# A change to a kernel

A Trainium2 kernel in raw Bass for eight cores. Each change is traced through the code before it is run; then its result is given, and at the end why.

## The inputs

From the reference program:

~~~python
kernel_name = 'mk_sandwich_d1_jaxref_1024_4cd6b0'
def setup_inputs(seed: int = 0):
    np.random.seed(seed)
    _w = jnp.asarray
    def _L0_attn_setup():
        import jax, jax.numpy as jnp
        import numpy as np
        B, N, QD = (4, 4096, 1024)
        HEADS, DIM_HEAD = (8, 64)
        HID = HEADS * DIM_HEAD
        SCALE = DIM_HEAD ** (-0.5)
        key = jax.random.key(seed)
        ks = jax.random.split(key, 6)
        s_in = 1.0 / np.sqrt(QD)
        s_h = 1.0 / np.sqrt(HID)
        return {'x': jax.random.normal(ks[0], (B, N, QD), dtype=jnp.float32), 'Wq': jax.random.uniform(ks[1], (QD, HID), jnp.float32, -s_in, s_in), 'Wk': jax.random.uniform(ks[2], (QD, HID), jnp.float32, -s_in, s_in), 'Wv': jax.random.uniform(ks[3], (QD, HID), jnp.float32, -s_in, s_in), 'Wo': jax.random.uniform(ks[4], (HID, QD), jnp.float32, -s_h, s_h), 'bo': jax.random.uniform(ks[5], (QD,), jnp.float32, -s_h, s_h)}
    _L0_attn_in = _L0_attn_setup()
    def _L0_ffn_setup():
        import jax, jax.numpy as jnp
        import numpy as np
        TOP_K = 2
        key = jax.random.key(seed)
        ks = jax.random.split(key, 8)
        B, S, D = (2, 2048, 1024)
        N_r, N_s = (16, 2)
        u = jax.random.normal(ks[0], (B, S, D), dtype=jnp.float32)
        centroids = jax.random.normal(ks[1], (N_r, D), dtype=jnp.float32)
        expert_biases = jnp.zeros((N_r,), dtype=jnp.float32)
        Wr = jax.random.normal(ks[2], (N_r, D, D), dtype=jnp.float32) * (1.0 / np.sqrt(D))
        br = jax.random.normal(ks[3], (N_r, D), dtype=jnp.float32) * 0.01
        Ws = jax.random.normal(ks[4], (N_s, D, D), dtype=jnp.float32) * (1.0 / np.sqrt(D))
        bs = jax.random.normal(ks[5], (N_s, D), dtype=jnp.float32) * 0.01
        return {'u': u, 'centroids': centroids, 'expert_biases': expert_biases, 'Wr': Wr, 'br': br, 'Ws': Ws, 'bs': bs}
    _L0_ffn_in = _L0_ffn_setup()
    _d = {
        "L0_attn_x": _L0_attn_in["x"],
        "L0_attn_Wq": _L0_attn_in["Wq"],
        "L0_attn_Wk": _L0_attn_in["Wk"],
        "L0_attn_Wv": _L0_attn_in["Wv"],
        "L0_attn_Wo": _L0_attn_in["Wo"],
        "L0_attn_bo": _L0_attn_in["bo"],
        "L0_ffn_centroids": _L0_ffn_in["centroids"],
        "L0_ffn_expert_biases": _L0_ffn_in["expert_biases"],
        "L0_ffn_Wr": _L0_ffn_in["Wr"],
        "L0_ffn_br": _L0_ffn_in["br"],
        "L0_ffn_Ws": _L0_ffn_in["Ws"],
        "L0_ffn_bs": _L0_ffn_in["bs"],
    }
    _x0 = _d["L0_attn_x"]
    _d["L0_attn_x"] = jax.random.normal(jax.random.fold_in(jax.random.key(seed), 1), (8, 4096, 1024), dtype=_x0.dtype)
    del _x0
    return _d
~~~

## The kernel

This version passes the check below. Parts that the changes do not touch are left out, as marked.

~~~python
from contextlib import contextmanager
import numpy as np
import ml_dtypes
import concourse.bass as bass
import concourse.mybir as mybir
from concourse.bass_utils import run_bass_kernel_spmd
F32 = mybir.dt.float32
BF16 = mybir.dt.bfloat16
U32 = mybir.dt.uint32
I32 = mybir.dt.int32
AF = mybir.ActivationFunctionType
ALU = mybir.AluOpType
AX = mybir.AxisListType
N_CORES = 8
NTOK = 4096
D = 1024
P = 128
NT = NTOK // P
# ... lines 19 to 23 left out
NE = 16
NSH = 2
EPS = 1e-5
CAP = NTOK // P
SURE = 2 * NTOK // P
NSLOT = 2 * NTOK // P + NE - 1
# ... lines 30 to 35 stand in the diff
WSZ = 8 * D
HALF = WSZ // 2
class Queues:
    def __init__(self):
        self.lists = {k: [] for k in "PVAGS"}
        self.count = {}
        self.token = {}
        self.sem = {}
        self.seen = {}
        self.now = None
    def own(self, eng, fn):
        self.lists[eng].append((fn, None, 0))
    def put(self, eng, key, fn, chan=None, n=1):
        chan, step = (chan, 16 * n) if chan else (eng, 1)
        self.count[chan] = self.count.get(chan, 0) + step
        assert key not in self.token, key
        self.token[key] = (chan, self.count[chan])
        self.lists[eng].append((fn, chan, step))
    def wait(self, e, *key):
        chan, value = self.token[key]
        mark = (self.now, chan)
        if self.seen.get(mark, 0) < value:
            self.seen[mark] = value
            e.wait_ge(self.sem[chan], value)
    def emit(self, eng, e):
        self.now = eng
        for fn, chan, step in self.lists[eng]:
# ... lines 63 to 65 left out
            if chan != eng:
                for one in done:
                    one.then_inc(self.sem[chan], 16)
            else:
                if done is not None:
                    done.then_inc(self.sem[chan], 1)
@contextmanager
def from_table(nc, e, prefix, tab, row, cols):
    first = nc.next_id()
    regs = [e.alloc_register(f"row{row}_{c}_{first}") for c, _ in cols]
    for reg, (c, _) in zip(regs, cols):
        e.reg_load(reg, tab[row:row + 1, c:c + 1])
    yield [(reg, e.snap(reg, donate=True).with_bounds(min_val=0, max_val=m)) for reg, (_, m) in zip(regs, cols)]
    for reg in regs:
        e.free_register(reg)
    for n in range(first, nc.next_id()):
        try:
            tmp = nc.lookup_reg(f"{prefix}_tmp_{n}")
        except ValueError:
            continue
        e.free_register(bass.RegisterHandle(name=tmp.name, engine=tmp.engine))
def build_nc():
    nc = bass.Bass("TRN2", target_bir_lowering=False)
    def ext(name, shape, dt=F32):
        return nc.dram_tensor(name, shape, dt, kind="ExternalInput").ap()
# ... lines 91 to 98 left out
    wr = ext("wr", [NE, P, WSZ])
    ws = ext("ws", [NSH, P, WSZ])
# ... lines 101 to 107 stand in the diff
    wbf = internal("wbf", [NE + 1, P, WSZ], BF16)
    xd = internal("xd", [NE * NTOK, D], BF16)
    yr = internal("yr", [NSLOT * P, D], F32)
    gtd = internal("gtd", [NE + NSH, NTOK], BF16)
    size = 212736
    base, _ = nc.bump_sbuf(size, "left", align_bytes=128)
    AT = nc.alloc_sbuf_tensor_at
    def at(name, shape, dt, off):
        return AT(name, shape, dt, offset=base + off)
    XH = 0
    WB = 131072
# ... lines 119 to 122 left out
    def const(name, shape, dt):
        n = int(np.prod(shape[1:])) * (2 if dt == BF16 else 4)
        t = at(name, shape, dt, cur[0])
        cur[0] += (n + 31) // 32 * 32
        return t
    sq = const("sq", [P, 4 * P], BF16)
    eye = sq[:, 0:P]
    upper = sq[:, P:2 * P]
    ones = sq[:, 2 * P:3 * P]
# ... lines 132 to 144 stand in the diff
    gate = const("gate", [P, 2 * NT], F32)
    cA = const("cA", [P, NT], F32)
    nm2 = const("nm2", [P, NT], F32)
# ... lines 148 to 155 stand in the diff
    rs = [const(f"rs{i}", [P, 4], F32) for i in range(2)]
# ... lines 157 to 168 left out
    s4 = const("s4", [P, 64], F32)
    mx = const("mx", [P, 32], F32)
# ... lines 171 to 183 left out
    TM = (cur[0] + 127) // 128 * 128
# ... lines 185 to 211 left out
    ub = [at(f"ub{i}", [P, D], BF16, (WB + 16384 if i < 8 else TM + 4096 - 16384) + i * 2048) for i in range(NU)]
    uT = [at(f"uT{i}", [P, D], BF16, TM + i * 2048) for i in range(2)]
# ... lines 214 to 227 stand in the diff
    brx = at("brx", [NE + NSH, D], BF16, RO)
    assert TM + 17408 <= size, (TM, size)
# ... lines 230 to 237 left out
    Q = Queues()
    put, wait = Q.put, Q.wait
# ... lines 240 to 255 left out
    def setup():
# ... lines 257 to 265 left out
        put("G", ("wk",), lambda e: (wait(e, "X", 0), [e.dma_start(out=wkb[:], in_=wk[:])])[-1], "d_wk")
        put("G", ("wv",), lambda e: (wait(e, "X", 3), [e.dma_start(out=wvb[:], in_=wv[:])])[-1], "d_wv")
        put("G", ("wq",), lambda e: (wait(e, "wk"), [e.dma_start(out=wqb[:], in_=wq[:])])[-1], "d_wq")
# ... lines 269 to 279 left out
    def X(t):
        def f(e):
            if t >= RES + 4:
                wait(e, "H", t - 4)
            if t >= 8:
                wait(e, "X", t - 8)
# ... lines 286 to 289 left out
    def ST(t):
        g, i = divmod(t, 4)
        def f(e):
            wait(e, "X", t)
# ... lines 294 to 315 left out
        def f(e):
            wait(e, "RS", g)
            if t >= 2:
                wait(e, "TH", t - 2)
            return e.tensor_scalar(hb[t % 2][:], xt(t)[:], ag[g % 2][:, 2 * i:2 * i + 1],
                                   rs[g % 2][:, i:i + 1], ALU.subtract, ALU.mult)
        put("V", ("H", t), f)
    def TH(t):
        key = ("TH", t)
# ... lines 325 to 337 left out
        def f(e):
            wait(e, "TH", t)
            if g >= 2:
                wait(e, "Q", 4 * (g - 2) + 3)
            o = hT[g % 2][:].rearrange("p (k n) -> p k n", k=8)[:, :, i * P:(i + 1) * P]
            return e.copy(o, pT[rT.bank(("TH", t))][:].rearrange("p (k n) -> p k n", k=8))
        put("A", ("EH", t), f)
    def K(g, c):
        key = ("K", g, c)
# ... lines 347 to 391 left out
        def f(e):
            wait(e, "TK", g, 3)
            if g >= 1:
                wait(e, "E", g - 1)
            return e.copy(ek[h][:], pK[h])
# ... lines 397 to 399 left out
        key = ("V", t)
# ... lines 401 to 412 left out
        def f(e):
            wait(e, "V", t)
            if t >= 4:
                wait(e, "E", t // 4 - 1)
            return e.copy(vb[t % 4][:], pm[rM.bank(("V", t))])
        put("A", ("EV", t), f)
    def E(g):
        key = ("E", g)
# ... lines 421 to 435 left out
        def f(e):
            wait(e, "DK", g)
            wait(e, "EU", g - 1)
            return e.activation(alk[:], dmk[:], AF.Exp)
# ... lines 440 to 465 left out
        key = ("Q", t)
# ... lines 467 to 491 left out
        def f(e):
            wait(e, "QS", t)
            if t >= 2:
                wait(e, "QN", t - 2)
            return e.activation(qe[t % 2][:], qs[t % 2][:], AF.Exp)
        put("A", ("QE", t), f)
    def QR(t):
        def f(e):
            wait(e, "QE", t)
            if t >= 2:
                wait(e, "QN", t - 2)
            e.tensor_reduce(qsm[t % 2][:].rearrange("p (h o) -> p h o", o=1), heads(qe[t % 2][:]), AX.X, ALU.add)
            e.drain()
            return e.reciprocal(rq[t % 2][:], qsm[t % 2][:])
        put("V", ("QR", t), f)
    def QN(t):
        def f(e):
            wait(e, "QR", t)
            if t >= 2:
                wait(e, "TQ", t - 2)
            return e.tensor_tensor(heads(qn[t % 2][:]), heads(qe[t % 2][:]), over(rq[t % 2][:]), ALU.mult)
        put("G", ("QN", t), f)
    def TQ(t):
        key = ("TQ", t)
        rT.take(key, ("EQ", t))
        def f(e):
            wait(e, "QN", t)
            rT.free(e, key)
            for c in range(4):
                m = e.transpose(pT[rT.bank(key)][:, c * P:(c + 1) * P], qn[t % 2][:, c * P:(c + 1) * P], eye)
            return m
        put("P", key, f)
    def EQ(t):
        def f(e):
            wait(e, "TQ", t)
            return e.copy(qT[t][:], pT[rT.bank(("TQ", t))][:, 0:512])
# ... lines 528 to 551 left out
        def f(e):
            if q >= 4:
                wait(e, "PS", q - 4)
            return [e.dma_start(out=stg[q % 4][:], in_=wr[n][:, c])]
# ... lines 556 to 558 left out
        def f(e):
            wait(e, "PL", q)
            return [e.dma_start(out=wbf[n][:, c], in_=stg[q % 4][:])]
# ... lines 562 to 565 left out
    def first_pass():
# ... lines 567 to 573 left out
        for g in range(NG):
# ... lines 575 to 629 left out
            V(t[1])
# ... lines 631 to 647 stand in the diff
            EV(t[2])
            EK(g, 0)
            EK(g, 1)
# ... lines 651 to 672 stand in the diff
            QS(t[1])
            QR(t[0])
# ... lines 675 to 685 stand in the diff
                TC()
# ... lines 687 to 714 left out
    def TC():
        key = ("TC",)
        rT.take(key, ("EC",))
        def tc(e):
            wait(e, "EU", NG - 1)
# ... lines 720 to 724 left out
        put("V", ("EC",), lambda e: (wait(e, "TC"), e.tensor_copy(ctxT[:], pT[rT.bank(key)][:, 0:512]))[-1])
# ... lines 726 to 767 left out
    def X2(t):
        def f(e):
            wait(e, "Q", NT - 1)
# ... lines 771 to 806 left out
        def f(e):
            wait(e, "S1", t)
            if t >= 2:
                wait(e, "Y", t - 2)
            e.activation(lv[t % 2][:, 0:1], ag[t % 2][:, 1:2], AF.Ln, bias=epsc[:])
            e.drain()
            return e.activation(rs[t % 2][:, 0:1], lv[t % 2][:, 0:1], AF.Exp, scale=-0.5)
# ... lines 814 to 844 left out
        def f(e):
            wait(e, "SQ", t)
            if t % 2:
                return e.tensor_scalar(un(t)[:], xh[t][:], nm2[:, t:t + 1], rs2[:, t:t + 1], ALU.add, ALU.mult)
            e.drain()
            return e.activation(un(t)[:], xh[t][:], AF.Identity, bias=nr2[:, t:t + 1], scale=rs2[:, t:t + 1])
        put("V" if t % 2 else "A", ("U", t), f)
    def TU(t):
        key = ("TU", t)
        rT.take(key, ("EU2", t))
        def f(e):
            wait(e, "U", t)
            rT.free(e, key)
            for k in range(8):
                m = e.transpose(pT[rT.bank(key)][:, k * P:(k + 1) * P], un(t)[:, k * P:(k + 1) * P], eye)
            return m
        put("P", key, f)
    def EU2(t):
        def f(e):
            wait(e, "TU", t)
            if t >= 2:
                wait(e, "SC", t - 2)
            return e.copy(uT[t % 2][:], pT[rT.bank(("TU", t))][:])
# ... lines 868 to 919 left out
        def f(e):
            wait(e, "RA", b)
            if b >= 1:
                wait(e, "RW", b - 1)
            n = 17 * BATCHES[b][1]
            return e.activation(e4[:, 0:n], d4[:, 0:n], AF.Exp)
# ... lines 926 to 928 left out
        before = BATCHES[b - 1][1] if b else 4
# ... lines 930 to 976 left out
        def f(e):
            wait(e, "RB", b)
            if b >= 1:
                wait(e, "RC", b - 1)
            e.matmul(counts(b), upper, M4[:, 0:n], start=True, stop=False)
            return e.matmul(counts(b), ones, Mc[:, 0:n], start=False, stop=True)
        put("P", ("RK", b), f)
    def TG(b):
        key = ("TG", b)
        rT.take(key, ("EG", b))
        def f(e):
            wait(e, "RW", b)
            rT.free(e, key)
            for i in range(BATCHES[b][1]):
                m = e.transpose(pT[rT.bank(key)][0:NE, i * P:(i + 1) * P], Gb[:, i * 16:(i + 1) * 16], eye)
            return m
# ... lines 993 to 995 left out
        def f(e):
            wait(e, "TG", b)
            if b >= 1:
                wait(e, "GD", b - 1)
            return e.copy(gts[:, 0:w * P], pT[rT.bank(("TG", b))][0:NE, 0:w * P])
# ... lines 1001 to 1022 left out
    def SCAT(b, part=None):
        t0, w = BATCHES[b]
        def f(e):
# ... lines 1026 to 1031 left out
            else:
                wait(e, "S1", min(NT - 1, t0 + w + 5 + part))
# ... lines 1034 to 1043 left out
    def second_pass():
        plan = {}
        for b, (t0, w) in enumerate(BATCHES):
            done = t0 + w + 3
            late = b >= NB - 3
            steps = (0, 1, 1, 2) if b == NB - 3 else (0, 0, 0, 1) if late else (0, 1, 2, 3)
# ... lines 1050 to 1055 stand in the diff
                for i in range(w):
                    plan.setdefault(done + 2 + i, []).append((SCAT, b, i))
        for s in range(NT + 4):
# ... lines 1059 to 1089 left out
            q, odd = divmod(s, 2)
            if 24 + q < 4 * len(PRE):
                if odd:
                    PS(24 + q)
                else:
# ... lines 1095 to 1106 stand in the diff
            wait(e, "RC", NB - 2)
            w = BATCHES[-1][1]
            return e.matmul(n16p, ones, Mc[:, 16 * w:16 * (w + 1)], start=True, stop=True)
# ... lines 1110 to 1123 stand in the diff
            wait(e, "RX", NB - 1)
            dr = e.drain
# ... lines 1126 to 1134 left out
            dr()
            e.scalar_tensor_tensor(B, T, float(P), A, ALU.mult, ALU.is_le)
# ... lines 1137 to 1210 stand in the diff
            if n == 0:
                wait(e, "GD", NB - 1)
                wait(e, "TG", NB - 1)
                e.tensor_copy(yf[:], pos[:])
                e.drain()
            for c in range(4 * n, 4 * n + 4):
                e.tensor_scalar(rt1[:], eall[:], float(c), off[:, c:c + 1], ALU.is_equal, ALU.mult)
                e.drain()
                m = e.tensor_tensor(yf[:], yf[:], rt1[:], ALU.add)
                e.drain()
# ... lines 1221 to 1249 stand in the diff
        with e.Else():
            with e.If_eq(buf, 1):
# ... lines 1252 to 1267 stand in the diff
                for q in range(4 * len(PRE) - 4, 4 * len(PRE)):
# ... lines 1269 to 1278 stand in the diff
        with e.If_ne(buf, 3):
            dma().then_inc(sem, 16)
        with e.Else():
            e.nop().then_inc(sem, 16)
# ... lines 1283 to 1294 stand in the diff
            with from_table(nc, e, "SP", tabi, j, cols) as regs:
                def dma():
                    rows = xb[bass.ds(regs[0][1], 1), :, :].rearrange("a p d -> (a p) d")
                    return e.dma_start(out=xs[j % 4][:], in_=rows)
                if j < SURE:
                    dma().then_inc(Q.sem[f"d_xl{j % 4}"], 16)
                else:
                    unless_last(e, regs[1][0], Q.sem[f"d_xl{j % 4}"], dma)
# ... lines 1303 to 1305 left out
        key = ("TX2", j)
        rT.take(key, ("EX", j))
        def f(e):
            wait(e, "XL", j)
            rT.free(e, key)
            for k in range(8):
                m = e.transpose(pT[rT.bank(key)][:, k * P:(k + 1) * P], xs[j % 4][:, k * P:(k + 1) * P], eye)
            return m
        put("P", key, f)
# ... lines 1315 to 1321 stand in the diff
            if j >= SURE:
                wait(e, "EX", j - 2)
            b = pT[rT.bank(("TX2", j))]
            if j % 2:
# ... lines 1326 to 1345 stand in the diff
                    m = e.matmul(pa[j % 2][:, o * 512:(o + 1) * 512], xsT[j % 2][:, k * P:(k + 1) * P],
                                 wfull[:, c:c + 512], start=(k == 0), stop=(k == 7))
                m.then_inc(Q.sem["P"], 1)
# ... lines 1349 to 1355 stand in the diff
                    with e.If_eq(buf, 1):
                        both(e, 1, first)
# ... lines 1358 to 1362 left out
    def EO(j, o):
# ... lines 1364 to 1372 stand in the diff
                wait(e, "EO", j - 3, o)
            s = slice(o * 512, (o + 1) * 512)
            if o == 0:
# ... lines 1376 to 1399 stand in the diff
    def PASS(j):
        def f(e):
            if not passed:
                seen = dict(Q.seen)
            else:
                seen = passed[0][2]
            reg = e.alloc_register(f"pass{j}")
            e.reg_load(reg, tabi[j:j + 1, 0:1])
            for o in range(2):
                wait(e, "EO", j - 2, o)
# ... lines 1410 to 1413 left out
    def PASSED():
        def f(e):
            total = Q.token[("MM2", NSLOT - 1)][1]
            while passed:
                j, branch, seen, reg = passed.pop()
                branch.__exit__(None, None, None)
                with e.Else():
                    e.matmul(pa[j % 2][:, 0:P], eye, eye, start=True, stop=True).then_inc(
                        Q.sem["P"], total - skipped_from[j])
                e.free_register(reg)
            Q.seen.clear()
            Q.seen.update(seen)
# ... lines 1426 to 1437 stand in the diff
        EX(0)
        for j in range(NSLOT):
            if j >= SURE:
                skipped_from[j] = Q.count["P"]
# ... lines 1442 to 1451 stand in the diff
            if j == 1:
# ... lines 1453 to 1456 left out
                YP(j - 5)
# ... lines 1458 to 1467 stand in the diff
            wait(e, "YP", 3)
# ... lines 1469 to 1471 left out
    def slots_done(e):
        wait(e, "MM2", NSLOT - 1)
    def GT(c):
        def f(e):
            if c == 0:
                wait(e, "GD", NB - 1)
# ... lines 1478 to 1483 left out
    def UR(t):
        def f(e):
            if t >= 4:
                wait(e, "SH", t - 4)
            elif t >= 2:
                for j in range(NSLOT - 3, NSLOT):
                    wait(e, "YS", j)
            else:
                slots_done(e)
            if t % 2 == 0:
                wait(e, "NR")
# ... lines 1495 to 1497 left out
    def TS(t):
        key = ("TS", t)
        rT.take(key, ("ES", t))
        def f(e):
            wait(e, "UR", t)
            rT.free(e, key)
            for k in range(8):
                m = e.transpose(pT[rT.bank(key)][:, k * P:(k + 1) * P], ub2[t % 4][:, k * P:(k + 1) * P], eye)
            return m
        put("P", key, f)
    def ES(t):
        def f(e):
            wait(e, "TS", t)
            if t == 0:
                slots_done(e)
            if t >= 2:
                wait(e, "SH", t - 2)
            return e.activation(uT2[t % 2][:], pT[rT.bank(("TS", t))][:], AF.Copy, scale=0.5)
        put("A", ("ES", t), f)
    def SH(t):
# ... lines 1518 to 1524 stand in the diff
                wait(e, "EO", NSLOT - 1, 1)
# ... lines 1526 to 1529 left out
            for o in range(2):
                b = pa[t % 2][:, o * 512:(o + 1) * 512]
                e.matmul(b, gtx[t // 8 % 2][:, t % 8 * P:(t % 8 + 1) * P], brx[:, o * 512:(o + 1) * 512],
                         start=True, stop=False)
# ... lines 1534 to 1540 stand in the diff
    def RG(t, k):
# ... lines 1542 to 1596 left out
        def f(e):
            wait(e, "BF", t)
            if t >= 2:
                wait(e, "OUT", t - 2)
            return e.activation(zo[t % 2][:], xh[t][:], AF.Identity, bias=fb[t % 2][:, 0:1])
# ... lines 1602 to 1612 left out
    def last_pass():
# ... lines 1614 to 1627 left out
        for s in range(NT + 2):
# ... lines 1629 to 1635 left out
            if s in (9, 17):
# ... lines 1637 to 1648 stand in the diff
        def end(e):
# ... lines 1650 to 1656 left out
        def f(e):
            wait(e, "set")
            return e.memset(hv[:], 0.5)
# ... lines 1660 to 1667 left out
    tables()
# ... lines 1669 to 1675 stand in the diff
    with nc.Block() as block:
        @block.sync
        def _(e):
            Q.emit("S", e)
        @block.gpsimd
        def _(e):
# ... lines 1682 to 1686 left out
        def _(e):
            Q.emit("P", e)
        @block.vector
        def _(e):
            Q.emit("V", e)
        @block.scalar
        def _(e):
# ... lines 1694 to 1707 stand in the diff
    return cst, sq.astype(ml_dtypes.bfloat16)
def kernel(L0_attn_x, L0_attn_Wq, L0_attn_Wk, L0_attn_Wv, L0_attn_Wo,
# ... lines 1710 to 1720 left out
    cst, sq = constants()
# ... lines 1722 to 1740 left out
~~~

## The check

Each version is built for the chip and then run in the instruction-level simulator with its race detector on. The run must end, and the outputs must be finite and agree with the reference within bounds. A version can fail by a data race, a semaphore race, a deadlock, NaN or inf, wrong values, a read of memory that it has not written, or a refusal by the build. The simulator fills memory that was never written with NaN and refuses most reads of bytes that still belong to an earlier tile. The race detector takes semaphore waits and drains, with what follows from them, as order. Queue order serves between TensorE's matmuls and transposes, except in the row-tile case below; on another engine it does not order a compute instruction's write after an earlier compute instruction's read, whatever the distance. It also counts as data races, when nothing orders them, two engines on one PSUM bank and 32-partition quadrant, reads included; two matmuls from different row tiles of one tiling mode into one bank and quadrant; and two Pool instructions in which different Q7 cores both read or both write the same 16 partitions, the cores being counted from each operand's start partition. A wait on an engine's compute instruction covers its earlier compute instructions. Most reads of SBUF or PSUM bytes last written under another tensor's name are refused, padding included.

## Change 1, to the kernel above

~~~diff
--- before.py
+++ after.py
@@ -30,6 +30,8 @@
 NU = 13
 RES = 13
 PRE = (1, 2, 4, 6, 8, 10, 12, 14)
+VISIT = 4
+NEAR = 8
 BATCHES = [(4 * b, 4) for b in range(7)] + [(28, 2), (30, 2)]
 NB = len(BATCHES)
 QTR = 2 * D
@@ -101,7 +103,7 @@
     brr = ext("brr", [NE, D])
     bss = ext("bss", [NSH, D])
     sq_in = ext("sq_in", [P, 4 * P], BF16)
-    cst_in = ext("cst_in", [P, 80])
+    cst_in = ext("cst_in", [P, 96])
     out = nc.dram_tensor("out", [NTOK, D], F32, kind="ExternalOutput").ap()
     def internal(name, shape, dt):
         return nc.dram_tensor(name, shape, dt, kind="Internal").ap()
@@ -132,13 +134,13 @@
     rows3 = sq[:, 3 * P:4 * P]
     ct = const("ct", [P, 8 * NE], BF16)
     ebr = const("ebr", [P, NE], F32)
-    cst = const("cst", [P, 80], F32)
+    cst = const("cst", [P, 96], F32)
     iota16 = cst[:, 0:16]
     ebase = cst[:, 16:32]
     thr32 = cst[:, 32:64]
-    thr5 = cst[:, 64:69]
-    pcol = cst[:, 69:70]
-    prep = cst[:, 71:80]
+    odd = cst[:, 64:80]
+    pcol = cst[:, 80:81]
+    prep = cst[:, 81:90]
     ones16 = const("ones16", [P, 16], F32)
     epsc = const("epsc", [P, 1], F32)
     pos = const("pos", [P, 2 * NT], U32)
@@ -148,8 +150,8 @@
     rs2 = const("rs2", [P, NT], F32)
     nr2 = const("nr2", [P, NT], F32)
     eall = const("eall", [P, 2 * NT], F32)
-    zidx = const("zidx", [P, NE], U32)
-    tabi = const("tabi", [P, 6], I32)
+    zidx = const("zidx", [P, NE + 1], U32)
+    tabi = const("tabi", [P, 8], I32)
     bn = [const(f"bn{i}", [P, 12], F32) for i in range(2)]
     ag = [const(f"ag{i}", [P, 8], F32) for i in range(2)]
     lv = [const(f"lv{i}", [P, 4], F32) for i in range(2)]
@@ -214,14 +216,14 @@
     gts = at("gts", [NE, 512], BF16, TM + 16384)
     ypos = at("ypos", [P, 2 * NT], U32, TM + 16384)
     yf = at("yf", [P, 2 * NT], F32, TM + 16640)
-    zero = at("zero", [P, D], BF16, WB + 32768)
+    zero = at("zero", [P, D], BF16, TM + 14336)
     wfull = at("wfull", [P, 3 * WSZ], BF16, WB)
     xs = [at(f"xs{i}", [P, D], BF16, V8 + i * 2048) for i in range(4)]
     xsT = [at(f"xsT{i}", [P, D], BF16, TM + i * 2048) for i in range(2)]
     ro = [at(f"ro{i}", [P, D], F32, TM + 4096 + i * 4096) for i in range(3)]
-    rr = [at(f"rr{i}", [P, D], F32, WB + (i * 4096 if i < 4 else 32768)) for i in range(5)]
-    zo = [at(f"zo{i}", [P, D], F32, WB + 36864 + i * 4096) for i in range(2)]
-    uT2 = [at(f"uT2_{i}", [P, D], BF16, WB + 45056 + i * 2048) for i in range(2)]
+    rr = [at(f"rr{i}", [P, D], F32, WB + i * 4096) for i in range(5)]
+    zo = [at(f"zo{i}", [P, D], F32, WB + 20480 + i * 4096) for i in range(2)]
+    uT2 = [at(f"uT2_{i}", [P, D], BF16, WB + 28672 + i * 2048) for i in range(2)]
     gtx = [at(f"gtx{i}", [NE + NSH, NTOK // 4], BF16, V8 + i * 2048) for i in range(2)]
     acc = [at(f"acc{i}", [P, D], F32, TM + i * 4096) for i in range(3)]
     ub2 = [at(f"ub2_{i}", [P, D], BF16, (V8 + 4096 if i < 2 else TM + 8192) + i * 2048) for i in range(4)]
@@ -631,17 +633,14 @@
             TK(g, 2)
             if n:
                 H(n[1])
-                TH(n[0])
             X4(g, 1)
-            if n:
-                EH(n[0])
             EV(t[1])
             V(t[2])
             TK(g, 3)
             if n:
-                TH(n[1])
+                TH(n[0])
                 H(n[2])
-                EH(n[1])
+                EH(n[0])
             X4(g, 2)
             if g == NG - 1:
                 WO()
@@ -651,22 +650,24 @@
             PL(3 * g + 2)
             V(t[3])
             if n:
-                TH(n[2])
+                TH(n[1])
                 H(n[3])
-                EH(n[2])
+                EH(n[1])
             X4(g, 3)
             EV(t[3])
             PS(3 * g + 1)
             QQ(t[0])
             if n:
-                TH(n[3])
-                EH(n[3])
+                TH(n[2])
+                EH(n[2])
             else:
                 E(g)
             QS(t[0])
             QE(t[0])
             QQ(t[1])
             if n:
+                TH(n[3])
+                EH(n[3])
                 E(g)
             else:
                 EU(g)
@@ -675,11 +676,11 @@
             QN(t[0])
             QE(t[1])
             QQ(t[2])
-            if n:
-                EU(g)
             QS(t[2])
             QR(t[1])
             QN(t[1])
+            if n:
+                EU(g)
             if not n:
                 TQ(t[0])
                 EQ(t[0])
@@ -1050,6 +1051,9 @@
             for one, i in zip((RA, RB, RC, RW), steps):
                 if one is not RW or b < NB - 1:
                     plan.setdefault(done + i, []).append((one, b))
+            if b == NB - 1:
+                plan[done].append((ZZ,))
+                plan[done].append((LD0, 2))
             if late:
                 plan[done + steps[2]].append((SCAT, b))
             else:
@@ -1095,12 +1099,13 @@
                     PL(24 + q)
             if s == 20:
                 LD0(0)
-                ZZ()
+            if s == NT - 1:
+                LD0(1)
     def ZZ():
         def zz(e):
-            wait(e, "W", 17)
+            wait(e, "W", NT - 1)
             return e.memset(zero[:], 0.0)
-        put("V", ("ZZ",), zz)
+        put("G", ("ZZ",), zz)
     def tables():
         def cn(e):
             wait(e, "RB", NB - 1)
@@ -1110,14 +1115,15 @@
         put("P", ("CN",), cn)
         n16 = s4[:, 0:16]
         T = s4[:, 16:32]
-        S = s4[:, 32:48]
         A = s4[:, 48:64]
         B = d4[:, 0:16]
         off = d4[:, 16:32]
         tmp = d4[:, 32:48]
-        sc = [mx[:, i:i + 1] for i in range(24)]
-        big = xsT[0][:].bitcast(F32)
-        tf = at("tf", [P, 8], F32, TM + 15488)
+        sc = [mx[:, i:i + 1] for i in range(32)]
+        big = xsT[1][:].bitcast(F32)
+        wk16 = [big[:, 16 * i:16 * i + 16] for i in range(20)]
+        hc = big[:, 320:337]
+        tf = big[:, 352:360]
         def zx(e):
             wait(e, "CN")
             wait(e, "SC", NT - 1)
@@ -1137,74 +1143,118 @@
             dr()
             e.scalar_tensor_tensor(tmp, B, float(2 * NE * NTOK), tmp, ALU.mult, ALU.add)
             dr()
-            return e.tensor_copy(zidx[:], tmp)
+            return e.tensor_copy(zidx[:, 0:1], tmp[:, 0:1])
         put("V", ("ZX",), zx)
-        def tb(e):
+        one, oth, Tx, key, TI = wk16[0:5]
+        def total(e, out, a, b, col):
+            e.scalar_tensor_tensor(out, a, 1.0, b, ALU.mult, ALU.mult, accum_out=col)
+        def zy(e):
             wait(e, "ZX")
             dr = e.drain
-            e.tensor_tensor_scan(S, ones16[:], T, 0.0, ALU.mult, ALU.add)
-            dr()
-            e.tensor_scalar(sc[21], S[:, 15:16], -1.0, pcol, ALU.add, ALU.min)
-            e.tensor_scalar(sc[22], S[:, 15:16], -1.0, pcol, ALU.add, ALU.is_ge)
-            dr()
-            e.tensor_tensor(S, S, T, ALU.subtract)
-            e.tensor_scalar(sc[18], sc[22], -3.0, 3.0, ALU.mult, ALU.add)
-            e.tensor_scalar(sc[23], sc[21], -1.0, None, ALU.add)
-            dr()
-            e.tensor_scalar(A, S, sc[21], None, ALU.is_le)
-            e.tensor_scalar(B, S, sc[23], None, ALU.is_le)
-            e.tensor_scalar(tmp, iota16, -float(NTOK), None, ALU.mult)
-            dr()
-            e.reduce_sum(sc[0], A, axis=AX.X)
-            e.reduce_sum(sc[1], B, axis=AX.X)
-            e.scalar_tensor_tensor(off, S, float(P), tmp, ALU.mult, ALU.add)
-            dr()
-            e.tensor_tensor(tmp, A, S, ALU.mult)
-            dr()
-            e.reduce_max(sc[2], tmp, axis=AX.X)
-            e.tensor_scalar(sc[3], sc[0], -1.0, None, ALU.add)
-            e.tensor_tensor(sc[5], sc[0], sc[1], ALU.subtract)
-            dr()
-            e.tensor_tensor(sc[4], sc[21], sc[2], ALU.subtract)
-            e.tensor_tensor(sc[6], sc[5], sc[22], ALU.mult)
-            e.tensor_scalar(sc[7], sc[0], 15.0, None, ALU.is_le)
-            e.tensor_scalar(sc[16], sc[0], 1.0, 16.0, ALU.add, ALU.min)
-            dr()
-            e.tensor_scalar(tf[:, 5:6], sc[3], float(CAP), sc[4], ALU.mult, ALU.add)
-            e.tensor_tensor(sc[14], sc[6], sc[7], ALU.mult)
-            e.tensor_tensor(tf[:, 1:2], sc[6], sc[0], ALU.mult)
-            e.tensor_scalar(A[:, 0:5], thr5, sc[3], None, ALU.is_le)
-            e.tensor_scalar(B[:, 0:5], thr5, sc[16], None, ALU.is_le)
-            dr()
-            e.reduce_sum(sc[10], A[:, 0:5], axis=AX.X)
-            e.reduce_sum(sc[11], B[:, 0:5], axis=AX.X)
-            e.tensor_tensor(sc[19], sc[14], sc[16], ALU.mult)
-            dr()
-            e.tensor_scalar(sc[12], sc[10], -3.0, sc[3], ALU.mult, ALU.add)
-            e.tensor_scalar(tf[:, 3:4], sc[11], -3.0, sc[16], ALU.mult, ALU.add)
-            e.tensor_scalar(A[:, 0:9], prep, sc[19], None, ALU.is_equal)
-            dr()
-            e.reduce_sum(sc[20], A[:, 0:9], axis=AX.X)
-            dr()
-            e.tensor_scalar(tf[:, 0:1], sc[12], sc[18], 3.0, ALU.add, ALU.min)
-            e.tensor_tensor(tf[:, 4:5], sc[20], sc[19], ALU.mult)
-            dr()
-            e.tensor_tensor(tf[:, 2:3], sc[19], tf[:, 4:5], ALU.subtract)
-            dr()
-            return e.tensor_copy(tabi[:], tf[:, 0:6])
+            e.tensor_tensor_scan(TI, ones16[:], T, 0.0, ALU.mult, ALU.add)
+            e.scalar_tensor_tensor(key, T, 16.0, iota16, ALU.mult, ALU.add)
+            e.tensor_scalar(wk16[5], iota16, -float(NTOK), None, ALU.mult)
+            dr()
+            e.reduce_max(sc[0], key[:, 3:16], axis=AX.X)
+            e.tensor_tensor(Tx, TI, T, ALU.subtract)
+            dr()
+            e.tensor_scalar(one, key, sc[0], None, ALU.is_equal)
+            e.scalar_tensor_tensor(off, Tx, float(P), wk16[5], ALU.mult, ALU.add)
+            dr()
+            total(e, wk16[6], one, tmp, sc[1])
+            e.scalar_tensor_tensor(wk16[7], one, float(2 * NE * NTOK), tmp, ALU.mult, ALU.add)
+            total(e, wk16[8], one, iota16, sc[2])
+            total(e, wk16[9], one, T, sc[3])
+            total(e, wk16[10], one, Tx, sc[4])
+            e.tensor_scalar(oth, one, -1.0, 1.0, ALU.mult, ALU.add)
+            dr()
+            e.tensor_copy(zidx[:, 1:16], wk16[7][:, 1:16])
+            return e.tensor_copy(zidx[:, 16:17], sc[1])
+        put("V", ("ZY",), zy)
+        def tb(e):
+            wait(e, "ZY")
+            dr = e.drain
+            big_id, big_n, big_tx, total_n = sc[2], sc[3], sc[4], TI[:, 15:16]
+            own, g, pi, E, Sx, gt, v1, w, w1, tgt, buf, G, F, J, I = wk16[5:20]
+            jm, dummy = sc[5], sc[6]
+            e.memset(hc[:, 0:3], 0.0)
+            e.tensor_tensor(own, T, oth, ALU.mult)
+            e.tensor_scalar(g, T, -1.0, float(VISIT), ALU.mult, ALU.add)
+            e.tensor_scalar(gt, iota16, big_id, None, ALU.is_gt)
+            e.scalar_tensor_tensor(w1, iota16, big_id, iota16, ALU.is_gt, ALU.subtract)
+            e.tensor_scalar(jm, total_n, -1.0, pcol, ALU.add, ALU.min)
+            e.tensor_scalar(dummy, total_n, pcol, None, ALU.is_le)
+            dr()
+            e.tensor_tensor_scan(pi, ones16[:], own, 0.0, ALU.mult, ALU.add)
+            e.scalar_tensor_tensor(g, g, 0.0, oth, ALU.max, ALU.mult)
+            e.tensor_scalar(w, w1, -1.0, 2.0, ALU.mult, ALU.add)
+            e.tensor_scalar(v1, w1, -1.0, 1.0, ALU.mult, ALU.add)
+            e.tensor_tensor(buf, odd, gt, ALU.is_equal)
+            dr()
+            e.tensor_tensor_scan(hc[:, 3:17], ones16[:, 0:14], g[:, 2:16], 0.0, ALU.mult, ALU.add)
+            e.scalar_tensor_tensor(w1, w, big_id, w, ALU.is_ge, ALU.add)
+            e.tensor_scalar(buf, buf, -1.0, 2.0, ALU.mult, ALU.add)
+            dr()
+            e.tensor_scalar(hc[:, 3:17], hc[:, 3:17], big_n, None, ALU.min)
+            e.scalar_tensor_tensor(tgt, w, 15.5, w1, ALU.is_lt, ALU.mult)
+            e.tensor_tensor(buf, buf, oth, ALU.mult)
+            dr()
+            e.tensor_tensor(E, pi, hc[:, 0:16], ALU.add)
+            e.tensor_copy(tgt[:, 0:1], big_id)
+            e.memset(buf[:, 0:1], 0.0)
+            dr()
+            e.tensor_tensor(Sx, E, own, ALU.subtract)
+            e.tensor_scalar(F, E, jm, None, ALU.is_le)
+            e.scalar_tensor_tensor(J, E, pcol, oth, ALU.is_equal, ALU.mult)
+            dr()
+            e.scalar_tensor_tensor(I, Sx, jm, F, ALU.is_le, ALU.subtract)
+            total(e, gt, F, own, sc[7])
+            total(e, w, J, tgt, sc[8])
+            total(e, g, J, buf, tf[:, 3:4])
+            dr()
+            e.reduce_sum(sc[9], I, axis=AX.X)
+            total(e, w1, I, iota16, sc[10])
+            total(e, pi, I, Sx, sc[11])
+            total(e, G, I, Tx, sc[12])
+            total(e, F, I, buf, sc[13])
+            total(e, J, I, v1, sc[14])
+            e.tensor_scalar(g[:, 0:9], prep, sc[8], None, ALU.is_equal)
+            dr()
+            last = sc[15]
+            e.tensor_scalar(last, sc[9], -1.0, 1.0, ALU.mult, ALU.add)
+            e.tensor_tensor(sc[16], jm, sc[11], ALU.subtract)
+            e.reduce_sum(sc[17], g[:, 0:9], axis=AX.X)
+            e.tensor_tensor(sc[18], pcol, dummy, ALU.mult)
+            e.tensor_scalar(sc[19], dummy, 3.0, None, ALU.mult)
+            dr()
+            e.tensor_tensor(sc[20], last, sc[7], ALU.mult)
+            e.scalar_tensor_tensor(sc[21], last, big_id, sc[10], ALU.mult, ALU.add)
+            e.scalar_tensor_tensor(sc[22], last, big_tx, sc[12], ALU.mult, ALU.add)
+            e.scalar_tensor_tensor(sc[23], last, float(NE), sc[14], ALU.mult, ALU.add)
+            e.tensor_copy(tf[:, 4:5], sc[17])
+            e.tensor_copy(tf[:, 2:3], sc[8])
+            e.tensor_tensor(tf[:, 0:1], sc[13], sc[19], ALU.max)
+            dr()
+            e.tensor_tensor(sc[24], sc[16], sc[20], ALU.subtract)
+            dr()
+            e.scalar_tensor_tensor(tf[:, 1:2], sc[24], 0.0, sc[23], ALU.is_equal, ALU.mult)
+            e.scalar_tensor_tensor(tf[:, 5:6], sc[21], float(CAP), sc[24], ALU.mult, ALU.add)
+            e.scalar_tensor_tensor(tf[:, 6:7], sc[22], sc[24], sc[18], ALU.add, ALU.max)
+            dr()
+            return e.tensor_copy(tabi[:, 0:7], tf[:, 0:7])
         put("V", ("TB",), tb)
     def ZF(n):
         def f(e):
             wait(e, "ZX")
             wait(e, "ZZ")
-            if n == 1:
+            if n:
                 wait(e, "TB")
-            if n >= 8:
+            if 8 <= n < NE:
                 wait(e, "ZF", n - 8)
             return [e.indirect_dma_start(
                 out=xd[:], out_offset=bass.IndirectOffsetOnAxis(ap=zidx[:, n:n + 1], axis=0),
                 in_=zero[:], in_offset=None, bounds_check=last_row[0], oob_is_err=False)]
-        put("G", ("ZF", n), f, f"d_zf{n % 8}")
+        put("G", ("ZF", n), f, f"d_zf{n % 8 if n < NE else 8}")
     def YP(n):
         off = d4[:, 16:32]
         def f(e):
@@ -1221,29 +1271,25 @@
             return m if n < 3 else e.tensor_copy(ypos[:], yf[:])
         put("V", ("YP", n), f)
     def LD0(n):
+        b = (0, 2, 1)[n]
         def f(e):
             if n == 0:
                 wait(e, "W", 15)
             if n == 1:
+                wait(e, "W", NT - 1)
+            if n == 2:
                 wait(e, "SCAT", batch_of[NT - 6])
                 wait(e, "TU", NT - 6)
-            if n == 2:
-                wait(e, "W", NT - 1)
-                for k in range(NE - 8, NE):
-                    wait(e, "ZF", k)
             if n:
                 for q in range(4 * n - 4, 4 * n):
                     wait(e, "PS", q)
-            return [e.dma_start(out=wfull[:, n * WSZ + h * QTR:n * WSZ + (h + 1) * QTR],
+            return [e.dma_start(out=wfull[:, b * WSZ + h * QTR:b * WSZ + (h + 1) * QTR],
                                 in_=(wbf if n else wr)[n][:, h * QTR:(h + 1) * QTR]) for h in range(4)]
-        put("G", ("LD0", n), f, f"d_v{n}" if n else "d_w0", 4)
-    def loads_until(n):
-        kind = [m for m in range(NE + 1) if (m in PRE or m == NE) == (n in PRE or n == NE)]
-        return sum(m <= n and m % 3 == n % 3 for m in kind)
-    def fetch(e, b, src, chan, part):
+        put("G", ("LD0", n), f, f"d_w{b}", 4)
+    def fetch(e, b, src, part):
         for h in part:
             e.dma_start(out=wfull[:, b * WSZ + h * QTR:b * WSZ + (h + 1) * QTR],
-                        in_=src[:, h * QTR:(h + 1) * QTR]).then_inc(Q.sem[f"{chan}{b}"], 16)
+                        in_=src[:, h * QTR:(h + 1) * QTR]).then_inc(Q.sem[f"d_w{b}"], 16)
     def by_buffer(e, buf, one):
         with e.If_eq(buf, 0):
             one(0)
@@ -1252,16 +1298,7 @@
                 one(1)
             with e.Else():
                 one(2)
-    def WL(j, h):
-        def f(e):
-            wait(e, "TB")
-            wait(e, "MM2", j - 1)
-            with from_table(nc, e, "Pool", tabi, j, ((2, NE - 1), (3, 2))) as ((reg, val), (buf, _)):
-                with e.If_ne(reg, 0):
-                    src = wr[bass.ds(val, 1), :, :].rearrange("a p c -> (a p) c")
-                    by_buffer(e, buf, lambda b: fetch(e, b, src, "d_w", (2 * h, 2 * h + 1)))
-        Q.own("G", f)
-    def WH(j):
+    def WL(j):
         def f(e):
             if j == 1:
                 wait(e, "TB")
@@ -1269,10 +1306,17 @@
                     wait(e, "PS", q)
                 wait(e, "WSO", NG - 1)
             wait(e, "MM2", j - 1)
-            with from_table(nc, e, "Pool", tabi, j, ((4, NE), (3, 2))) as ((reg, val), (buf, _)):
-                with e.If_ne(reg, 0):
-                    src = wbf[bass.ds(val, 1), :, :].rearrange("a p c -> (a p) c")
-                    by_buffer(e, buf, lambda b: fetch(e, b, src, "d_v", range(4)))
+            def load(src, most):
+                with from_table(nc, e, "Pool", tabi, j, ((2, most), (3, 2))) as ((_, val), (buf, _)):
+                    weights = src[bass.ds(val, 1), :, :].rearrange("a p c -> (a p) c")
+                    by_buffer(e, buf, lambda b: fetch(e, b, weights, range(4)))
+            with from_table(nc, e, "Pool", tabi, j, ((2, NE),)) as ((some, _),):
+                with e.If_ne(some, 0):
+                    with from_table(nc, e, "Pool", tabi, j, ((4, 1),)) as ((prepared, _),):
+                        with e.If_eq(prepared, 0):
+                            load(wr, NE - 1)
+                        with e.Else():
+                            load(wbf, NE)
         Q.own("G", f)
     xb = xd.rearrange("(b p) d -> b p d", p=P)
     def unless_last(e, buf, sem, dma):
@@ -1283,12 +1327,15 @@
     def XL(j):
         def f(e):
             if j == 0:
-                wait(e, "TB")
                 wait(e, "W", NT - 1)
                 wait(e, "SCAT", NB - 2)
                 wait(e, "SCAT", NB - 1)
+                wait(e, "ZF", 0)
+                return [e.dma_start(out=xs[0][:], in_=xd[0:P, :])]
+            wait(e, "TB")
+            wait(e, "ZF", NE)
             if j < NE:
-                wait(e, "ZF", j)
+                wait(e, "ZF", min(j + 1, NE - 1))
             if j >= 4:
                 wait(e, "TX2", j - 4)
             cols = ((5, NE * CAP - 1), (0, 3)) if j >= SURE else ((5, NE * CAP - 1),)
@@ -1315,7 +1362,9 @@
     def EX(j):
         def f(e):
             wait(e, "TX2", j)
-            if j < 2:
+            if j == 0:
+                wait(e, "SC", NT - 1)
+            if j == 1:
                 wait(e, "TB")
             if j >= 2:
                 wait(e, "MM2", j - 2)
@@ -1326,20 +1375,33 @@
                 return e.tensor_copy(xsT[1][:], b[:])
             return e.copy(xsT[0][:], b[:])
         put("V" if j % 2 else "A", ("EX", j), f)
+    def arrival(e, j, b, first):
+        loads = ([(NE, 2)], [(v + 1, v // 2) for v in range(2, 15, 2)],
+                 [(v + 1, v // 2 + 1) for v in range(1, 14, 2)])[b]
+        for code, m in loads:
+            if code == NE or code <= j + 1:
+                with e.If_eq(first, code):
+                    e.wait_ge(Q.sem[f"d_w{b}"], 64 * m)
+    def RD(j):
+        def f(e):
+            with from_table(nc, e, "Activation", tabi, j, ((1, NE),)) as ((first, _),):
+                with e.If_ne(first, 0):
+                    with from_table(nc, e, "Activation", tabi, j, ((0, 2),)) as ((buf, _),):
+                        by_buffer(e, buf, lambda b: arrival(e, j, b, first))
+            e.sem_inc(Q.sem["rd"], 16)
+            return []
+        put("A", ("RD", j), f, "rd")
     def MM2(j):
         def f(e, o):
             wait(e, "EX", j)
             if j == 0:
-                wait(e, "TB")
                 wait(e, "Y", NT - 1)
             if j >= 2:
                 wait(e, "EO", j - 2, o)
-            return None
         def both(e, b, first):
-            with e.If_ne(first, 0):
-                for n in range(b, min(NE, j + 1), 3):
-                    with e.If_eq(first, n + 1):
-                        e.wait_ge(Q.sem[f"d_v{b}" if n in PRE else f"d_w{b}"], 64 * loads_until(n))
+            if 0 < j < NEAR:
+                with e.If_ne(first, 0):
+                    arrival(e, j, b, first)
             for o in range(2):
                 for k in range(8):
                     c = b * WSZ + k * D + o * 512
@@ -1349,7 +1411,18 @@
         def f0(e):
             f(e, 0)
             f(e, 1)
-            with from_table(nc, e, "PE", tabi, j, ((0, 3), (1, NE))) as ((buf, _), (first, _)):
+            if j == 0:
+                wait(e, "LD0", 0)
+                both(e, 0, None)
+                return
+            if j == 1:
+                wait(e, "TB")
+            if j >= NEAR:
+                wait(e, "RD", j)
+            cols = ((0, 3), (1, NE)) if j < NEAR else ((0, 3),)
+            with from_table(nc, e, "PE", tabi, j, cols) as regs:
+                buf = regs[0][0]
+                first = regs[-1][0]
                 with e.If_eq(buf, 0):
                     both(e, 0, first)
                 with e.Else():
@@ -1364,9 +1437,11 @@
         def f(e):
             wait(e, "MM1" if o == 0 else "MM2", j)
             if j < 3:
-                wait(e, "TB")
                 wait(e, "SCAT", NB - 2)
                 wait(e, "SCAT", NB - 1)
+                if j == 2:
+                    for n in range(8, NE + 1):
+                        wait(e, "ZF", n)
             else:
                 wait(e, "YS", j - 3)
             if j >= SURE:
@@ -1376,24 +1451,31 @@
                 return e.copy(ro[j % 3][:, s], pa[j % 2][:, s])
             return e.tensor_copy(ro[j % 3][:, s], pa[j % 2][:, s])
         put("A" if o == 0 else "V", ("EO", j, o), f)
+    yb = yr.rearrange("(b p) d -> b p d", p=P)
     def ys(j):
         return f"d_ys{j % 3}" if j < SURE else f"d_ye{j}"
     def YS(j):
         def f(e):
-            def rows():
-                wait(e, "EO", j, 0)
-                wait(e, "EO", j, 1)
-                return e.dma_start(out=yr[j * P:(j + 1) * P, :], in_=ro[j % 3][:])
-            if j < SURE:
-                return [rows()]
-            seen = dict(Q.seen)
-            with from_table(nc, e, "SP", tabi, j, ((0, 3),)) as ((buf, _),):
-                with e.If_ne(buf, 3):
+            if j == 0:
+                wait(e, "EO", 0, 0)
+                wait(e, "EO", 0, 1)
+                return [e.dma_start(out=yr[0:P, :], in_=ro[0][:])]
+            cols = ((6, NSLOT - 1), (0, 3)) if j >= SURE else ((6, NSLOT - 1),)
+            with from_table(nc, e, "SP", tabi, j, cols) as regs:
+                def rows():
+                    wait(e, "EO", j, 0)
+                    wait(e, "EO", j, 1)
+                    return e.dma_start(out=yb[bass.ds(regs[0][1], 1), :, :].rearrange("a p d -> (a p) d"),
+                                       in_=ro[j % 3][:])
+                if j < SURE:
+                    return [rows()]
+                seen = dict(Q.seen)
+                with e.If_ne(regs[1][0], 3):
                     rows().then_inc(Q.sem[ys(j)], 16)
                 with e.Else():
                     e.dma_start(out=yr[j * P:(j + 1) * P, :], in_=xh[j - SURE][:]).then_inc(Q.sem[ys(j)], 16)
-            Q.seen.clear()
-            Q.seen.update(seen)
+                Q.seen.clear()
+                Q.seen.update(seen)
             return []
         put("S", ("YS", j), f, ys(j))
     passed = []
@@ -1426,12 +1508,10 @@
         Q.own("P", f)
     skipped_from = {}
     def experts():
-        for n in range(4):
+        ZF(0)
+        ZF(NE)
+        for n in range(1, 8):
             ZF(n)
-        LD0(1)
-        for n in range(4, NE):
-            ZF(n)
-        LD0(2)
         for j in range(4):
             XL(j)
         TX2(0)
@@ -1442,10 +1522,15 @@
                 PASS(j)
             if j + 4 < NSLOT:
                 XL(j + 4)
+            if j == 0:
+                MM2(0)
             if j + 1 < NSLOT:
                 TX2(j + 1)
                 EX(j + 1)
-            MM2(j)
+            if j:
+                MM2(j)
+            if NEAR <= j + 1 < NSLOT:
+                RD(j + 1)
             EO(j, 0)
             EO(j, 1)
             YS(j)
@@ -1458,10 +1543,10 @@
             if j == 9:
                 BR()
             if j + 1 < NSLOT:
-                WL(j + 1, 0)
-                WH(j + 1)
-            if j >= 1:
-                WL(j, 1)
+                WL(j + 1)
+            if j == 0:
+                for n in range(8, NE):
+                    ZF(n)
         PASSED()
     def BR():
         def brx_f(e):
@@ -1518,7 +1603,7 @@
         def f(e):
             wait(e, "ES", t)
             if t == 0:
-                e.wait_ge(Q.sem["d_v1"], 64 * loads_until(NE))
+                e.wait_ge(Q.sem["d_w2"], 64 * 8)
                 wait(e, "BRX")
                 wait(e, "BSX")
                 wait(e, "EO", NSLOT - 1, 0)
@@ -1534,7 +1619,7 @@
                 e.matmul(b, eye, ub2[t % 4][:, o * 512:(o + 1) * 512], start=False, stop=False)
                 for k in range(8):
                     m = e.matmul(b, uT2[t % 2][:, k * P:(k + 1) * P],
-                                 wfull[:, WSZ + k * D + o * 512:WSZ + k * D + (o + 1) * 512],
+                                 wfull[:, 2 * WSZ + k * D + o * 512:2 * WSZ + k * D + (o + 1) * 512],
                                  start=False, stop=(k == 7))
             return m
         put("P", ("SH", t), f)
@@ -1637,12 +1722,12 @@
                 GT(s // 8 + 1)
             if 0 <= s - 2 < NT:
                 Z(s - 2)
+            if s + 3 < NT:
+                UR(s + 3)
             if s < NT:
                 CC(s)
             if 0 <= s - 2 < NT:
                 O(s - 2)
-            if s + 3 < NT:
-                UR(s + 3)
             if 0 <= s - 1 < NT:
                 RF(s - 1)
                 BF(s - 1)
@@ -1669,7 +1754,6 @@
     experts()
     last_pass()
     for b in range(3):
-        Q.count.setdefault(f"d_v{b}", 0)
         Q.count.setdefault(f"d_w{b}", 0)
     for name in Q.count:
         Q.sem[name] = nc.alloc_semaphore("s_" + name)
@@ -1694,14 +1778,14 @@
             Q.emit("A", e)
     return nc
 def constants():
-    cst = np.zeros((P, 80), np.float32)
+    cst = np.zeros((P, 96), np.float32)
     cst[:, 0:16] = np.arange(16)
     cst[:, 16:32] = np.arange(16) * CAP * P
     cst[:, 32:64] = np.arange(32) * P
     cst[:, 32] = -1.0
-    cst[:, 64:69] = (np.arange(5) + 1) * 3
-    cst[:, 69] = np.arange(P)
-    cst[:, 71:80] = [*PRE, NE]
+    cst[:, 64:80] = np.arange(16) % 2
+    cst[:, 80] = np.arange(P)
+    cst[:, 81:90] = [*PRE, NE]
     three = np.zeros((P, P))
     three[[0, 32, 64]] = 1.0
     sq = np.concatenate([np.eye(P), np.triu(np.ones((P, P)), 1), np.ones((P, P)), three], axis=1)
~~~

### Trace

1. Hunks in order.
- `VISIT`, `NEAR` added; `cst` widens to 96 columns with `odd` in place of `thr5` and `pcol`, `prep` moved; `zidx` gets 17 columns, `tabi` 8.
- `zero` moves to `TM + 14336`; `rr`, `zo`, `uT2` pack into `WB + 0..32767`.
- First pass: `TH`/`EH` slide one step later; `EU(g)` follows `QN(t[1])`.
- Second pass: `ZZ` (now Pool) and `LD0(2)` join the last batch; `LD0(1)` at `s == 31`.
- `tables`: scratch moves to `xsT[1]`; `zx` writes one column; `zy` is new; `tb` is rewritten.
- `ZF` gains n = 16 on `d_zf8`.
- `LD0` and `fetch` use `d_w{b}` only; `WL` and `WH` merge.
- `XL`, `EX`, `MM2`, `EO`, `YS` get table-free slot 0; `arrival` and `RD` (channel `rd`) are new.
- `experts` reordered; `SH` reads buffer 2; `UR` moves ahead of `CC`; `constants` follows `cst`.

2. First pass. Vector order is H(n1), H(n2), H(n3). `H(n2)` waits `TH(n0)`, which is put just before it, and `H(n3)` waits `TH(n1)`, likewise. `EH(n3)` now follows `QE(t0)` on ScalarE and waits only on `TH(n3)` and `Q` of the group two before its own. Each `rT.take` is still followed by its `EH`. No cycle appears in the printed lines; the ring's code is left out.

3. `zero` spans TM+14336..16383. `ub[i]` for i ≥ 8 starts at TM-12288+2048·i, so `ub[12]` covers TM+12288..14335 and ends just below; `gts` starts at TM+16384. `ro[2]` covers TM+12288..16383 and overlaps `zero`. Does `EO(2)` overwrite it under a running `ZF`? It waits `ZF` 8..16; `ZF(n)` for 8 ≤ n < 16 waits `ZF(n-8)`, so all 17 have completed. The attention tenants of these bytes are left out; `ZZ` waits `W 31`.

4. `ZZ` on Pool, then `ZF`: `wait(e, "ZZ")` is a semaphore wait on the Pool counter, so the memset is complete before the descriptor reads `zero`.

5. Weight buffers. Buffer 0 is WB+0..16383, buffer 1 WB+16384..32767, buffer 2 WB+32768..49151. `ub[0..7]` occupy buffer 1's bytes. `LD0(2)` has b = 1 and keeps the waits `SCAT batch_of[26]` and `TU 26` that formerly guarded buffer 1. `LD0(1)` has b = 2 and keeps `W 31`; the dropped `ZF` waits protected `zero`, which has left. `LD0(2)` is appended at step 35 (`done` = 30+2+3); batch 6's `SCAT` is put at step 32, earlier on Pool, so no self-wait.

6. Semaphore counts. Each load adds 64. In visit order (experts other than the largest, index v), `buf` is 2 for odd v and 1 for even v: left of the big id `gt` = 0, `odd == gt` for even experts gives 1; right of it v = e-1 and odd e gives 1. Column 0 is set to 0.
- Buffer 1: v = 2 is `LD0(2)`, count 1; v = 14 count 7; `arrival` uses v//2. Match.
- Buffer 2: v = 1 is `LD0(1)`, count 1; v = 13 count 7; the shared weights make 8, matching `64 * 8` in `SH`.
- Buffer 0: `LD0(0)` then the big expert, count 2, matching `(NE, 2)`.
The big id comes from `key[:, 3:16]`, so v = 0, 1, 2 are experts 0, 1, 2.

7. When loads fire. `J` is 1 at slot j = E[e], the slot right after e's last own slot; `tgt` is v+2 mapped past the big id, 16 for v = 13, 0 for v = 14, and the big id for column 0. `WL(j)` waits `MM2(j-1)`, so e's buffer is free. Can two experts share E, summing `tgt`? `E = pi + hc`, with hc[e] summing `g` over experts 2..e-1, capped at `big_n`; only an expert with zero slots collides. Printed `thr32[0] = -1` suggests every expert counts at least one slot; the lines forming `T` are left out. E of v = 13 is below the total, since v = 14 follows, so the shared load fires.

8. Big-expert slots fill [E[e], E[e]+g), until the running sum of `g` reaches the cap `big_n`. None come before E[2], because hc[0:3] = 0. For such a slot `I` is empty: F = 1 and `Sx <= jm` cancel for finished experts, and both are 0 for later ones. The local index is `jm - sum(F·own)`. For example, at j = E[2] it is 0, giving code 16. `T` averages at least 8192/16/128 = 4 slots. If no gap exists the big expert runs last, where the same formula holds. `tf[6] = Tx + local` matches `off = Tx·128 - 4096·e` used by `YP`; dummies get row j.

9. Scratch aliasing in `tb`. `wk16[5..10]` were junk in `zy`, apart from `wk16[7]`, read by the `zidx` copy; `wait ZY` covers it before `pi` is written. Group by group: `gt` is read in group 2 and rewritten in group 7; `w` is read in group 4, written in 7; `g` read in 3, written in 7 and 8; `F` and `J` are read in 7, written in 8; `pi` read in 5, written in 8. A drain separates each pair. In group 8 `I` is only read, and `sc[8]` comes from group 7. `hc` (320..336) and `tf` (352..359) fit in 512 floats; `tf` columns 0..6 are all written; `tabi` column 7 is never loaded.

10. `xsT[1]` aliases `uT[1]`. `zx` waits `SC 31`; `EX(1)` waits `TB`. `EX(0)` overwrites `uT[0]` after `SC 31`. Whether the left-out part of `zx` still names `S` cannot be seen. `accum_out` on `scalar_tensor_tensor` is new in `tables`; the Trainium skill does not say which reduction the builder gives it.

11. `zidx`. `ZF(0)` waits `ZX`; the others wait `TB`, which covers `ZY`. The big expert's own column is pushed out of bounds and handled by `ZF(16)`. `XL(j)` waits `ZF min(j+1, 15)`: slot j holds v ≤ j, so expert ≤ j+1. Closed. `XL(0)` reads expert 0's first rows after `ZF 0`.

12. Deadlock test on Pool: ZF 0, 16, 1..7, `WL(1)`, ZF 8..15. `WL(1)` waits `MM2(0)`, which needs `XL(0)` and `LD0 0`, and on TensorE now precedes `TX2(1)`. On SP the `XL` and `YS` come in the order XL0..4, YS0, XL5, YS1, XL6, YS2, XL7; `XL(7)` needs `ZF 8`, issued after `WL(1)`. `EO(2)` needs ZF 8..15, which depend on nothing later. Whether `YP` sits before `WL` on another queue does not alter this chain.

13. `RD(j)`. ScalarE order per trip: EX(j+1) if even, RD(j+1), EO(j,0). `RD(j+1)` may wait on a load issued by `WL(E[v-2])`, with E[v-2] ≤ j, which needs `MM2(j-1)` only; that needs `RD(j)` and earlier `EO`s, all ahead on the queue. For the big expert the load is `WL(E[0])`, at least two slots earlier. `tabi` on ScalarE: the earlier `EO(1,0)` waits `MM1(1)`, issued after `wait TB`. `rd` is raised by 16 in order by one engine; `MM2(j)` waits 16·(j-7). For dummy slots `first` is 0: local index is big_n-1 or, with `jm` the last slot, the last index; it is nonzero unless that expert has one slot, where `buf` 3 takes the buffer 2 arm and `arrival` finds no matching code there, so nothing is waited for.

14. `d_w{b}` waits. Each load's four DMAs share the semaphore and the wait is for the full 64·m. The Trainium skill, DMA: Bandwidth & Descriptors, warns that two in-flight transfers on one semaphore can fill each other's count. The next load on buffer b is issued after an `MM2` that follows the wait, so no later increment can meet it. For buffer 0, `WL(E[0])` follows `MM2(0)`'s wait on `LD0 0`.

15. Last pass. `rr`, `zo`, `uT2` overlay buffers 0 and 1. `ES(0)` calls `slots_done`; `Z` follows `ES(0)` on ScalarE; `RG`'s waits are left out. All loads into these buffers were awaited by matmuls before the last `MM2`. `UR(s+3)` waits `SH(s-1)`, put earlier.

16. No fault follows from the printed lines. Open points are the `accum_out` behaviour, `sem_inc` on ScalarE and register use in nested `from_table`. The riskiest new access is `EO(2)` writing `ro[2]` over `zero`, closed by `for n in range(8, NE + 1): wait(e, "ZF", n)`. The forecast is a pass.

Verdict before the run: it passes the check (chance of passing: 62 in 100).

### Result

The version failed with a data race.

~~~text
RaceCondition: Single-core race (core 0)
WRITE(ub2_3_250) without proper synchronization with prior op WRITE(ro2_232) which is DVE instruction #1108, but this WRITE is only synchronized with DVE instructions through #1105.
Prior Instruction I-26672 : DVE TensorCopy out=[dt.float32@ro2_232_set+512:[[1024, 128], [1, 512]]] in=[dt.float32@pa1_set+512:[[1024, 128], [1, 512]]]  update:S[s_V]++1
Current Instruction I-26682 : DVE TensorScalarPtr out=[dt.bfloat16@ub2_3_250_set:[[1024, 128], [1, 1024]]] in=[dt.float32@xh3_46_set:[[1024, 128], [1, 1024]], dt.float32@nm2_84_set+3:[[32, 128], [1, 1]], dt.float32@rs2_85_set+3:[[32, 128], [1, 1]]] op0=AluOpType.add reverse0=False op1=AluOpType.mult reverse1=False apply_transpose=False is_tensor_scalar_addr=False is_scalar_tensor_tensor=False is_tensor_tensor_scan=False negate_second_output=False  update:S[s_V]++1
~~~

## Trying a fix

The current write is `UR(3)` on DVE: `ub2_3` spans TM+14336..16383. The prior write is the upper half of `ro2`, the same bytes. `NSLOT` is 79, so the last writer there is `EO(77, 1)`, also on DVE. `UR(3)` waits `YS` 76 to 78, but for slots from `SURE` = 64 on, only the real arm of `YS` waits for `EO`. The dummy arm stores from `xh` and completes independently. DVE is therefore ordered through #1105, not #1108. Formerly `CC(0)` preceded `UR(3)` and likely waited, through `SH(0)`, for `EO(78, 1)`. Moving `UR(s + 3)` ahead of `CC(s)` exposed the gap. The repair supplies the `EO` wait in `UR`, keeping the move. `UR(2)` writes the other half of `ro2`, from `EO(77, 0)`, and gets the matching wait.

~~~diff
--- before.py
+++ after.py
@@ -1572,4 +1572,5 @@
                 wait(e, "SH", t - 4)
             elif t >= 2:
+                wait(e, "EO", NSLOT - 2, t % 2)
                 for j in range(NSLOT - 3, NSLOT):
                     wait(e, "YS", j)
~~~

`wait(e, "EO", NSLOT - 2, t % 2)` makes `UR(3)` wait for `EO(77, 1)` and `UR(2)` for `EO(77, 0)`. Both were put before the last pass, and neither depends on it, so a wait on the engine's own count cannot close a cycle. No count or space changes. `UR` from 4 on waits `SH`, which follows `EO(78)`. The remaining risk is a race or wrong value later in the last pass, whose gathers and left-out waits this first report may hide. Chance of passing: 74 in 100.

The patched version passed the check.

The run confirms that the missing `EO` wait was the fault, with the moved `UR` left where the change put it; the patched version was not run on a chip. The added wait on the last writer is real order and gives up no part of the change. The half for `UR(2)` was not tested alone, so its need is not proven. That `CC(0)` used to wait through `SH(0)` was guessed from left-out lines.

## Why change 1 failed

The message shows the check's rule: VectorE queue order alone does not order these two overlapping writes, so the later one needs a semaphore wait or a drain that covers the earlier one. Before the change, the unsafe dummy branch of `YS` was already there; what protected the bytes was likely a wait in `CC(0)`, which is left out. Likely only the checker objects (not run on a chip): `EO(78, 1)` lies between the writes. The Trainium skill, VectorE: DVE Perf Modes, measures one intervening op clearing a stale read; this pair is write-after-write.

The trace in hindsight. Step 15 went wrong: "`UR(s+3)` waits `SH(s-1)`, put earlier." That holds only for t ≥ 4. At s = 0 the moved call takes `elif t >= 2`, with no wait on `SH`. The step skipped the first trip and did not ask which waits that call lost by passing `CC(0)`. It listed `rr`, `zo` and `uT2` as overlays, but not `ub2`.

Step 3 computed `ro[2]` as TM+12288..16383 and did not see `ub2[2]` and `ub2[3]` on those bytes. The printed `ub2` offsets and the `e.Else()` branch of `YS` showed the gap in the call's own waits. The engine of `UR` and the waits of `CC` are left out.

Step 9 also called `wk16[5]` junk, but `zy` reads it to form `off`; `wait(e, "ZY")` covers it. Step 13 says that `MM2(j-1)` needs `RD(j)`; by `wait(e, "RD", j)` in `MM2(j)` it needs `RD(j-1)`, which is also ahead on the queue, so the conclusion stands. Step 16's "No fault follows from the printed lines" rests on step 15 and overlooks the gap. Its open points on `accum_out`, `sem_inc` and nested `from_table` caused no failure: the patched version keeps them all and passes.

To carry over. When a call is moved earlier in a loop, run its first trip by hand, list the last writers of its output bytes under other names, and check whether it relied on the waits of the call it now precedes. A wait on a DMA covers that DMA's producers only if every runtime branch of the DMA is ordered after them, by waits or drains in the branch or ahead of it.
